# A change to a kernel

A Trainium2 kernel in raw Bass. Each change is traced through the code before it is run; then its result is given, and at the end why.

## The inputs

From the reference program:

~~~python
kernel_name = 'mk_cond_resid_d4_seqx_r8_d8b294'
~~~

The reference program's inputs, by name, type and shape:

~~~text
x: float32 [8, 128, 128]
cond_8: float32 [8, 8]
L0_cond_W_base: float32 [128, 128]
L0_cond_b_base: float32 [128]
L0_cond_As: float32 [8, 16, 128]
L0_cond_Bs: float32 [8, 128, 16]
L1_cond_weight: float32 [8, 128, 128]
L1_cond_mask: float32 [128, 128]
L1_cond_bias: float32 [128]
L2_cond_skill_gate: float32 [8, 128, 512]
L2_cond_skill_up: float32 [8, 128, 512]
L2_cond_skill_down: float32 [8, 512, 128]
L2_cond_shared_gate: float32 [128, 512]
L2_cond_shared_up: float32 [128, 512]
L2_cond_shared_down: float32 [512, 128]
L3_cond_W_up: float32 [8, 256, 128]
L3_cond_b_up: float32 [8, 256]
L3_cond_W_gate: float32 [8, 256, 128]
L3_cond_b_gate: float32 [8, 256]
L3_cond_W_down: float32 [8, 128, 256]
L3_cond_b_down: float32 [8, 128]
~~~

## The kernel

This version passes the check below. Parts that the changes do not touch are left out, as marked.

~~~python
import concourse.bass as bass
from concourse import mybir
from contextlib import ExitStack
B, S, C = 8, 128, 128
E = 8
R = 16
I = 512
H = 256
T = I // 128
HC = H // 128
OL = E * C // 128
OH = C // OL
HALF = B // 2
N = HALF * S
Q = N // 2
TOP_K = 2
SCALING = 32.0 / R
STOP_SCALE = 1.0 / 12
# ... lines 19 to 25 stand in the diff
REST_PARTS = [(sum(_WIDTHS[:n]), width) for n, width in enumerate(_WIDTHS)]
REST = sum(_WIDTHS)
WARM = 6
def build(nc, x, head, rest_in, shared, skill, layer3, out):
    fp32, fp32r, i32 = mybir.dt.float32, mybir.dt.float32r, mybir.dt.int32
    ALU, ACT, AX = mybir.AluOpType, mybir.ActivationFunctionType, mybir.AxisListType
    ctx = ExitStack()
    with ctx:
        ctx.enter_context(nc.allow_non_contiguous_dma(reason="columns of biases"))
        def sb(name, shape, dt=fp32):
# ... lines 36 to 41 stand in the diff
        m2 = sb("m2", [128, B])
        eq = sb("eq", [128, B, E])
        val = sb("val", [128, B, E])
        val2 = sb("val2", [128, B, E])
        rank = sb("rank", [128, TOP_K, B])
        hot1 = sb("hot1", [128, B, E])
        rest = sb("rest", [128, B, E])
        chosen = sb("chosen", [128, B * TOP_K], i32)
# ... lines 50 to 65 left out
        rest_sb = sb("rest_sb", [128, REST + OL * C])
        base_t, mask_t, b0col, b1col, bias3 = (rest_sb[:, at:at + n] for at, n in REST_PARTS)
        bias_t = bias3.rearrange("p (n e) -> p n e", e=E)
        base_i = sb("base_i", [128, C])
        zeros = nc.const_aps.tensor(0.0, [128, 128], fp32)
        p1 = sb("p1", [C, B, C])
        b_mix = sb("b_mix", [128, B, C])
        p0 = sb("p0", [C, B, C])
        x_t = sb("x_t", [C, B * S])
# ... lines 75 to 97 stand in the diff
        bank = [ctx.enter_context(nc.psum_tensor(f"bank{n}", [128, 512], fp32)) for n in range(8)]
        g_ps, u_ps = bank[0:2], bank[2:4]
# ... lines 100 to 106 stand in the diff
        head_in, rest_landed = sem("head_in"), sem("rest_landed")
        x_loaded = sem("x_loaded")
        mix1_ready = sem("mix1_ready")
# ... lines 110 to 119 stand in the diff
        consts = sem("consts")
        base_ready = sem("base_ready")
        dve_step = sem("dve_step")
        routed, shifted_ready, expo_ready = sem("routed"), sem("shifted_ready"), sem("expo_ready")
        b_mixed, b_mixed2, p0_done, p0_ready = sem("b_mixed"), sem("b_mixed2"), sem("p0_done"), sem("p0_ready")
        p1_done, p1_ready = sem("p1_done"), sem("p1_ready")
        x1_done, x1_ready = sem("x1_done"), sem("x1_ready")
        x2_done, x2_ready = sem("x2_done"), sem("x2_ready")
        g_done, u_done, gelu_ready, hid_ready, down_done = (
# ... lines 129 to 134 stand in the diff
        out_done, out_ready = sem("out_done"), sem("out_ready")
        def columns(b):
            return bass.DynSlice(b * S, S)
        def at_least(v, n):
            return not isinstance(v, int) or v >= n
        def is_last(b):
            return isinstance(b, int) and b == B - 1
        def out_bank(b):
            return bank[0] if is_last(b) else bank[6]
        def up3_ps(b, c):
            return (bank[3], bank[2])[c] if is_last(b) else bank[7]
        def gate3_ps(b, c):
# ... lines 147 to 165 stand in the diff
            for q in range(2):
                sp.wait_ge(stored[q], 16 * (B // 2))
        with nc.Block() as block:
            @block.sync
            def _(sp):
                sp.dma_start(head_sb[:, :], head[:, :]).then_inc(head_in, 16)
                sp.dma_start(rest_sb[:, :], rest_in[:, :]).then_inc(rest_landed, 16)
                sp.dma_start(x_t[:, :], x[:, :]).then_inc(x_loaded, 16)
# ... lines 174 to 221 stand in the diff
            def _(pool):
                pool.memset(ident[:, :], 0.0).then_inc(pool_step, 1)
                pool.wait_ge(pool_step, 1)
                pool.affine_select(out=ident[:, :], in_=ident[:, :], compare_op=ALU.not_equal, fill=1.0, base=0,
# ... lines 226 to 231 left out
                pool.tensor_tensor(base_i[:, :], base_t, ident[:, :], ALU.add).then_inc(base_ready, 1)
                def shared_low_part(n):
                    pool.wait_ge(sh_high, n + 1)
                    pool.tensor_tensor(shared_l[:, n, :], shared_sb[:, n, :], shared_h[:, n, :].bitcast(fp32),
                                       ALU.subtract).then_inc(sh_low, 1)
                pool.wait_ge(val2_ready, 1)
                shared_low_part(0)
                shared_low_part(1)
                pool.wait_ge(ranked, 1)
                pool.tensor_scalar(chosen[:, :].rearrange("p (b k) -> p k b", k=TOP_K), rank[:, :, :], -1.0, float(E),
# ... lines 242 to 259 stand in the diff
                act.wait_ge(head_in, 16)
                for b in range(HALF, B):
                    act.activation(b_mix[:, b, :], b_sb, ACT.Copy, scale=wcol[:, b:b + 1]).then_inc(b_mixed2, 1)
                act.dma_start(shared_sb[:, 0:2, :], shared[:, 0:2, :]).then_inc(gate_up_in, 16)
                act.dma_start(shared_sb[:, 2, :], shared[:, 2, :]).then_inc(shared_down_in, 16)
                def round_shared(n):
                    act.wait_ge(gate_up_in if n < 2 else shared_down_in, 16)
                    act.activation(shared_h[:, n, :], shared_sb[:, n, :], ACT.Copy).then_inc(sh_high, 1)
                def stream1(n):
                    act.wait_ge(x1_done, n + 1)
                    act.activation(x1_t[:, Q * n:Q * (n + 1)], x1_ps[n][:, 0:Q], ACT.Identity, bias=b0col).then_inc(x1_ready, 1)
# ... lines 271 to 277 left out
                act.activation(expo_all[:, :], shifted_all[:, :], ACT.Exp).then_inc(expo_ready, 1)
                act.preload_act_table(ACT.Gelu_apprx_tanh)
                def gelu_step(k, n, ps):
                    act.wait_ge(g_done, k + 1)
# ... lines 282 to 290 stand in the diff
                        act.activation(silu3[:, q, c, :], up3_ps(b, c)[:, S * c:S * (c + 1)], ACT.Silu,
# ... lines 292 to 312 stand in the diff
                        act.wait_ge(down_done, k - 2)
                    act.activation(hid_h[:, k % 3, :], hid[:, k % 2, :], ACT.Copy).then_inc(hid_high, 1)
                gelu_step(0, 0, shg_ps[0])
# ... lines 316 to 326 stand in the diff
                add_bias3(B - 2, 0)
                add_bias3(B - 1, 1)
            @block.vector
            def _(dve):
# ... lines 331 to 344 left out
                for b in range(HALF):
                    dve.tensor_scalar(b_mix[:, b, :], b_sb, wcol[:, b:b + 1], None, ALU.mult).then_inc(b_mixed, 1)
                dve.wait_ge(dve_step, steps[0])
                dve.tensor_tensor(mix1[:, :].rearrange("p (b o) -> p b o", o=OH), delta[:, :].unsqueeze(1).broadcast_to([128, B, OH]),
                                  wcol.unsqueeze(2).broadcast_to([128, B, OH]), ALU.mult).then_inc(mix1_ready, 1)
                then(dve.reduce_max(m1[:, :], cond3, axis=AX.X))
                dve.tensor_tensor(shifted, cond3, over_e(m1[:, :]), ALU.subtract).then_inc(shifted_ready, 1)
                def weights0(h):
# ... lines 353 to 355 left out
                    dve.scalar_tensor_tensor(p0[:, HALF * h:HALF * (h + 1), :], bank[3 + h][:, :].rearrange("c (b o) -> c b o", o=C),
                                             SCALING, base_i[:, :].unsqueeze(1).broadcast_to([C, HALF, C]),
                                             ALU.mult, ALU.add).then_inc(p0_ready, 1)
                def weights1(h):
# ... lines 360 to 363 left out
                    dve.tensor_tensor(
# ... lines 365 to 367 left out
                        .broadcast_to([128, OL // 2, B, OH]), ALU.mult).then_inc(p1_ready, 1)
# ... lines 369 to 393 left out
                def stream2(dst, done, first, last, ps):
                    if dst is x2_h:
                        dve.wait_ge(x2_done, last)
                    dve.scalar_tensor_tensor(dst[:, Q * first:Q * last], ps, b1col, x1_t[:, Q * first:Q * last],
                                             ALU.add, ALU.add).then_inc(done, 1)
                def stream2_rest(h):
                    dve.wait_ge(x2_ready, 2 + h)
                    dve.tensor_tensor(x2_l[:, N * h:N * (h + 1)], x2_t[:, N * h:N * (h + 1)],
                                      x2_h[:, N * h:N * (h + 1)].bitcast(fp32), ALU.subtract).then_inc(x2_low, 1)
# ... lines 403 to 430 left out
                def weight_part():
                    settled()
                    mark(dve.tensor_scalar(wpart[:, :, :], wnorm[:, :, :], 1.0 - STOP_SCALE, None, ALU.mult))
                def expert_weights():
                    settled()
                    mark(dve.scalar_tensor_tensor(wsel[:, :].rearrange("p (b k) -> p b k", k=TOP_K), wnorm[:, :, :],
                                                  STOP_SCALE, wpart[:, :, :], ALU.mult, ALU.add))
                def bias_columns():
                    n = 2 * HC + 1
# ... lines 440 to 452 stand in the diff
                        dve.scalar_tensor_tensor(hid[:, n, :], gelu[:, n, :], wsel[:, bass.DynSlice(weight, 1)],
                                                 u_ps[n][:, :], ALU.mult, ALU.mult).then_inc(hid_ready, 1)
                def add_shared(h):
# ... lines 456 to 491 stand in the diff
                    for c in range(HC):
                        dve.scalar_tensor_tensor(gate3[:, c, :], gate3_ps(b, c)[:, S * c:S * (c + 1)],
                                                 bsel[:, HC + c, bass.DynSlice(b, 1)], half3[:, c, :],
                                                 ALU.add, ALU.mult).then_inc(gate3_ready, 1)
                def silu_gate3(b, q):
                    dve.wait_ge(gate3_ready, HC * (b + 1))
# ... lines 498 to 504 stand in the diff
                        if c == 0 or is_last(b):
                            dve.wait_ge(gate3_done, HC * b + (c + 1 if is_last(b) else HC))
                        dve.wait_ge(silu3_ready, HC * (b - (B - 2)) + c + 1)
                        if c == 0:
                            dve.wait_ge(out_done, b - 1)
# ... lines 510 to 530 stand in the diff
                first_share()
                hidden(2, 0)
                second_share()
                hidden(3, 1)
                share_sum()
                hidden(4, 0)
                share_scale()
                hidden(5, 1)
                norm_shares()
                hidden(6, 0)
                weight_part()
# ... lines 542 to 560 stand in the diff
                result_sum(B - 1, 1)
            @block.tensor
            def _(pe):
                for _ in range(WARM):
                    pe.matmul(bank[6][:, 0:128], zeros, zeros, start=True, stop=True)
                def mix0(first, last, mixed, count):
                    pe.wait_ge(mixed, count)
                    if first == 0:
                        pe.wait_ge(head_in, 16)
                    h, at = first // HALF, first % HALF
                    mm = pe.matmul(bank[3 + h][:, C * at:C * (at + last - first)], a_sb,
                                   b_mix[:, first:last, :].rearrange("p b o -> p (b o)"), start=True, stop=True)
                    if last % HALF == 0:
                        mm.then_inc(p0_done, 1)
                def mix1_part(begin, end):
                    for a in range(begin, end):
                        h, n = a // (OL // 2), a % (OL // 2)
                        mm = pe.matmul(bank[5 + h][:, 128 * n:128 * (n + 1)], rest_sb[:, REST + C * a:REST + C * (a + 1)], mix1[:, :], start=True, stop=True)
                        if n == OL // 2 - 1:
                            mm.then_inc(p1_done, 1)
                def product0(h):
                    pe.wait_ge(p0_ready, h + 1)
                    pe.wait_ge(x_loaded, 16)
                    for n in range(HALF):
                        b = HALF * h + n
                        mm = pe.matmul(x1_ps[b // 2][:, S * (b % 2):S * (b % 2 + 1)], p0[:, b, :], x_t[:, columns(b)],
                                       start=True, stop=True)
                        if b % 2 == 1:
                            mm.then_inc(x1_done, 1)
                def product1(h):
                    pe.wait_ge(p1_ready, 2)
                    for n in range(HALF):
# ... lines 593 to 595 left out
                        ps = x2_ps[n // 2][:, S * (n % 2):S * (n % 2 + 1)] if h == 0 else bank[4][:, S * n:S * (n + 1)]
                        mm = pe.matmul(ps, p1[:, b, :], x1_t[:, columns(b)], start=True, stop=True)
                        if n % 2 == 1:
                            mm.then_inc(x2_done, 1)
# ... lines 600 to 612 left out
                def shared_high(k, m):
                    h, t = k // T, k % T
                    ps, _ = shared_ps(k, m)
                    if m == 0 and k >= 3:
                        pe.wait_ge(hid_ready, k - 2)
# ... lines 618 to 624 left out
                def shared_middle(k, m):
                    h, t = k // T, k % T
                    ps, _ = shared_ps(k, m)
                    if k == 0:
                        pe.wait_ge(sh_low, m + 1)
                    pe.matmul(ps[:, :], shared_l[:, m, 128 * t:128 * (t + 1)], x2_h[:, N * h:N * (h + 1)], start=False, stop=False)
                def shared_low(k, m):
                    h, t = k // T, k % T
                    ps, done = shared_ps(k, m)
                    if m == 0 and t == 0:
                        pe.wait_ge(x2_low, h + 1)
                    pe.matmul(ps[:, :], shared_h[:, m, 128 * t:128 * (t + 1)], x2_l[:, N * h:N * (h + 1)], start=False, stop=True).then_inc(done, 1)
                def shared_down(k):
                    h, t, n = k // T, k % T, k % 3
                    pe.wait_ge(hid_high, k + 1)
                    if k == 0:
                        pe.wait_ge(sh_low, 3)
# ... lines 642 to 644 left out
                    pe.matmul(sh_acc[h][:, :], shared_h[:, 2, C * t:C * (t + 1)], hid_l[:, n, :], start=False, stop=(t == T - 1)
                              ).then_inc(down_done, 1)
                def gate_up(b, k):
                    step = NSH + TOP_K * b + k
                    w, landed, fill = pair_of(b, k)
                    pe.wait_ge(hid_ready, step - 1)
                    pe.wait_ge(landed, 16 * fill)
                    for n, (ps, done) in enumerate(((g_ps[k], g_done), (u_ps[k], u_done))):
                        for t in range(T):
# ... lines 654 to 722 stand in the diff
                shared_high(1, 1)
                shared_middle(0, 0)
                shared_middle(0, 1)
                shared_middle(1, 0)
                shared_middle(1, 1)
                shared_low(0, 0)
                shared_low(0, 1)
                shared_low(1, 0)
                shared_low(1, 1)
                for k in range(2, NSH):
# ... lines 733 to 735 left out
                    for m in range(2):
                        shared_low(k, m)
                    if k >= 3:
                        shared_down(k - 3)
                gate_up(0, 0)
                gate_up(0, 1)
# ... lines 742 to 757 stand in the diff
                product3(B - 2, 0, 0, 1)
                both_chunks3(B - 2, 0, 1)
                both_chunks3(B - 1, 1, 0)
                both_chunks3(B - 1, 1, 1)
                down3(B - 2, 0)
                down3(B - 1, 1)
        stores_landed(nc.sync)
def kernel(**inputs):
# ... lines 766 to 771 left out
    def gated(gate, up, down):
        lead = gate.shape[:-2]
        down = _np.swapaxes(down.reshape(*lead, T, 128, C), -3, -2).reshape(*lead, 128, I)
        return _np.stack([gate, up, down], axis=-2)
    def gated_twice(gate, up, down):
        plain = down.reshape(E, T, 128, C).transpose(0, 2, 1, 3).reshape(E, 128, I)
        by_quadrant = down.reshape(E, T, T, QUAD, C).transpose(0, 3, 1, 2, 4).reshape(E, 128, I)
        return _np.stack([plain, gate, up, by_quadrant], axis=2)
    up3, gate3 = (_np.swapaxes(of(name), 1, 2) for name in ("L3_cond_W_up", "L3_cond_W_gate"))
    down3 = of("L3_cond_W_down").reshape(E, C, HC, 128).transpose(0, 3, 2, 1).reshape(E, 128, H)
# ... lines 782 to 801 left out
        args.append(nc.dram_tensor(name, a.shape, _mybir.dt.from_np(a.dtype), kind="ExternalInput").ap())
# ... lines 803 to 805 left out
~~~

## The check

Each version is built for the chip and then run in the instruction-level simulator with its race detector on. The run must end, and the outputs must be finite and agree with the reference within bounds. A version can fail by a data race, a semaphore race, a deadlock, NaN or inf, wrong values, a read of memory that it has not written, or a refusal by the build. The simulator fills memory that was never written with NaN and refuses most reads of bytes that still belong to an earlier tile. The race detector takes semaphore waits and drains, with what follows from them, as order. Queue order serves between TensorE's matmuls and transposes, except in the row-tile case below; on another engine it does not order a compute instruction's write after an earlier compute instruction's read, whatever the distance. It also counts as data races, when nothing orders them, two engines on one PSUM bank and 32-partition quadrant, reads included; two matmuls from different row tiles of one tiling mode into one bank and quadrant; and two Pool instructions in which different Q7 cores both read or both write the same 16 partitions, the cores being counted from each operand's start partition. A wait on an engine's compute instruction covers its earlier compute instructions. Most reads of SBUF or PSUM bytes last written under another tensor's name are refused, padding included.

## Change 1, to the kernel above

~~~diff
--- before.py
+++ after.py
@@ -19,7 +19,8 @@
 NSH = 2 * T
 LOWEST = -3.0e38
 QUAD = 32
-FIRST, SECOND, THIRD = 4, 3, 3
+PAIRS, THIRD = 7, 3
+RING = 4
 TURNED = range(1, B - 1)
 HEAD = 2 * C + B + B * E
 _WIDTHS = [C, C, 1, 1, (2 * HC + 1) * E]
@@ -36,6 +37,10 @@
             return ctx.enter_context(nc.sbuf_tensor(name, shape, dt))
         def sem(name):
             return ctx.enter_context(nc.semaphore(name))
+        def both(rounded, plain, shape):
+            with nc.sbuf_tensor(rounded, shape, fp32r) as first:
+                pass
+            return first, sb(plain, shape)
         ident = sb("ident", [128, 128])
         rev = sb("rev", [128, E])
         m1 = sb("m1", [128, B])
@@ -75,23 +80,31 @@
         x1_t = sb("x1_t", [C, B * S])
         x2_t = sb("x2_t", [C, B * S])
         x2s = sb("x2s", [C, B * S])
-        shared_sb = sb("shared_sb", [128, 3, I])
-        shared_h, shared_l = sb("shared_h", [128, 3, I], fp32r), sb("shared_l", [128, 3, I], fp32r)
+        shared_h, home_h = both("shared_h", "home_h", [128, 3, I])
+        shared_l, home_l = both("shared_l", "home_l", [128, 3, I])
         x2_h, x2_l = sb("x2_h", [C, B * S], fp32r), sb("x2_l", [C, B * S], fp32r)
-        hid_h, hid_l = sb("hid_h", [128, 3, N], fp32r), sb("hid_l", [128, 3, N], fp32r)
-        first_w, second_w = sb("first_w", [128, FIRST, 3, I]), sb("second_w", [128, SECOND, 3, I])
-        wide_h, wide_l = sb("wide_h", [128, 2, 2, I], fp32r), sb("wide_l", [128, 2, 2, I], fp32r)
-        turned, hid_t = (a[:, :, :].rearrange("c (q b) o -> c q (b o)", q=2) for a in (p0, p1))
+        hid_h, home_hid = both("hid_h", "home_hid", [128, 3, N])
+        hid_l, late_w3 = both("hid_l", "late_w3", [128, 2 * 3, H])
+        hid_l = hid_l[:, :, :].rearrange("p n h -> p (n h)").rearrange("p (n i) -> p n i", n=3)
+        pair_low, pair_w = both("pair_low", "pair_w", [128, PAIRS, 3, I])
+        shared_low, shared_sb = both("shared_low", "shared_sb", [128, 3, I])
+        wide_h = sb("wide_h", [128, RING, 2, I], fp32r)
+        turned = [a[:, :, :].rearrange("c (j k) s -> c j k s", k=TOP_K) for a in (p0, p1)]
+        hid_t = [b_mix[:, :, :].rearrange("c (a k) s -> c a k s", k=TOP_K),
+                 x1_t[:, :].rearrange("c (a k s) -> c a k s", k=TOP_K, s=S)]
         gelu = sb("gelu", [128, 2, N])
         hid = sb("hid", [128, 2, N])
         w3 = sb("w3", [128, THIRD, 3, H])
+        homes = [pair_w[:, n, :, :] for n in range(PAIRS)] + [a[:, :, :] for a in (shared_sb, home_h, home_l, home_hid)]
+        lows = [pair_low[:, n, :, :] for n in range(PAIRS)] + [a[:, :, :] for a in (shared_low, shared_h, shared_l, hid_h)]
+        w3_homes = [w3[:, n, :, :] for n in range(THIRD)] + [late_w3[:, 3 * n:3 * (n + 1), :] for n in range(2)]
         bias_hot = sb("bias_hot", [128, 2 * HC + 1, B, E])
         bsel = sb("bsel", [128, 2 * HC + 1, B])
-        x3_t = sb("x3_t", [C, 2, S])
+        half_bias = sb("half_bias", [128, HC, B])
+        x3_t = sb("x3_t", [C, 4, S])
         x3b = sb("x3b", [C, 2, S])
         silu3 = sb("silu3", [128, 2, HC, S])
         half3 = sb("half3", [128, HC, S])
-        tanh3 = sb("tanh3", [128, HC, S])
         gate3 = sb("gate3", [128, HC, S])
         hid3 = sb("hid3", [128, 2, HC, S])
         out_sb = sb("out_sb", [C, 2, S])
@@ -100,7 +113,7 @@
         shg_ps = [bank[0], bank[1], bank[6]]
         def shu_ps(k):
             return bank[7] if k == 2 else (bank[2], bank[3], bank[4])[k % 3]
-        acc_ps = bank[4]
+        tanh3 = bank[7][:, HC * S:2 * HC * S].rearrange("p (c s) -> p c s", c=HC)
         x1_ps = [bank[0], bank[1], bank[2], bank[7]]
         x2_ps = [bank[3], bank[5]]
         sh_acc = [bank[5], bank[7]]
@@ -110,10 +123,10 @@
         gate_up_in, shared_down_in = sem("gate_up_in"), sem("shared_down_in")
         sh_high, sh_low = sem("sh_high"), sem("sh_low")
         x2_high, x2_low, hid_high, hid_low = sem("x2_high"), sem("x2_low"), sem("hid_high"), sem("hid_low")
-        first_in, second_in = [sem(f"first_in{n}") for n in range(FIRST)], [sem(f"second_in{n}") for n in range(SECOND)]
+        pair_in = [sem(f"pair_in{n}") for n in range(len(homes))]
         wide_high, wide_low = sem("wide_high"), sem("wide_low")
         turned_ready, swapped = sem("turned_ready"), [sem(f"swapped{n}") for n in range(2)]
-        w3_in = [sem(f"w3_in{n}") for n in range(THIRD)]
+        w3_in = [sem(f"w3_in{n}") for n in range(len(w3_homes))]
         stored = [sem(f"stored{n}") for n in range(2)]
         pool_step = sem("pool_step")
         val2_ready, ranked = sem("val2_ready"), sem("ranked")
@@ -129,6 +142,7 @@
             sem("g_done"), sem("u_done"), sem("gelu_ready"), sem("hid_ready"), sem("down_done"))
         x2s_ready = sem("x2s_ready")
         x3_ready = sem("x3_ready")
+        bias_ready = sem("bias_ready")
         up3_done, gate3_done, half3_ready, tanh3_ready, gate3_ready, hid3_ready = (
             sem("up3_done"), sem("gate3_done"), sem("half3_ready"), sem("tanh3_ready"), sem("gate3_ready"), sem("hid3_ready"))
         silu3_ready, x3b_ready = sem("silu3_ready"), sem("x3b_ready")
@@ -147,19 +161,19 @@
             return (bank[1], bank[4])[c] if is_last(b) else bank[5]
         def fills(b, q):
             return (b - q) // 2 + 1
+        def acc_ps(b):
+            return bank[0] if is_last(b) else bank[4]
         def pair_of(b, k):
-            return (first_w[:, b % FIRST, :, :], first_in[b % FIRST], b // FIRST + 1) if k == 0 else (
-                second_w[:, b % SECOND, :, :], second_in[b % SECOND], b // SECOND + 1)
-        def is_turned(b, k):
-            return k == 0 and b in TURNED
-        down_order = [(0, 0)]
-        for b in range(1, B):
-            down_order += [(b - 1, 1)] + [(b - 1, 0)] * (b - 1 in TURNED) + [(b, 0)] * (b not in TURNED)
-        down_order += [(B - 1, 1)]
+            p = TOP_K * b + k
+            return homes[p % len(homes)], pair_in[p % len(homes)], p // len(homes) + 1
+        def low_of(b, k):
+            return lows[(TOP_K * b + k) % len(homes)]
+        def third_of(b):
+            return w3_homes[b % len(w3_homes)], w3_in[b % len(w3_homes)], b // len(w3_homes) + 1
+        def ring_at(b, k):
+            return TOP_K * (b - TURNED[0]) + k
         def down_at(b, k):
-            return NSH + down_order.index((b, k)) + 1
-        def both_down(b):
-            return max(down_at(b, 0), down_at(b, 1))
+            return NSH + TOP_K * b + k + 1
         def swaps(b):
             return len([a for a in TURNED if a <= b and a % 2 == b % 2])
         def stores_landed(sp):
@@ -174,48 +188,78 @@
                 sp.wait_ge(routed, 1)
                 def expert(b, k):
                     return sp.value_load(chosen[0:1, bass.DynSlice(TOP_K * b + k, 1)], min_val=0, max_val=E - 1)
-                def load_pair(b, k, e, used=None):
+                def load_pair(b, k, e):
                     w, landed, _ = pair_of(b, k)
-                    if used is not None:
-                        sp.wait_ge(down_done, used)
-                    part = 1 if is_turned(b, k) else 0
+                    part = 1 if b in TURNED else 0
                     sp.dma_start(w, skill[bass.DynSlice(e, 1), :, part:part + 3, :].rearrange("o p n i -> (o p) n i")).then_inc(landed, 16)
                 def swap(b):
                     q = b % 2
-                    sp.wait_ge(turned_ready, b - TURNED[0] + 1)
+                    sp.wait_ge(turned_ready, TOP_K * (b - TURNED[0] + 1))
                     if b - 2 in TURNED:
-                        sp.wait_ge(down_done, down_at(b - 2, 0))
+                        sp.wait_ge(down_done, down_at(b - 2, 1))
                     for a in range(T):
-                        sp.dma_start(hid_t[:, q, S * a:S * (a + 1)], turned[QUAD * a:QUAD * (a + 1), q, :]).then_inc(swapped[q], 16)
+                        sp.dma_start(hid_t[q][:, a, :, :], turned[q][QUAD * a:QUAD * (a + 1), :, :, :]).then_inc(swapped[q], 16)
                 def load_w3(b, e, used=None):
                     if used is not None:
                         sp.wait_ge(out_done, used)
-                    sp.dma_start(w3[:, b % THIRD, :, :], layer3[bass.DynSlice(e, 1), :, :, :].rearrange("o p n h -> (o p) n h")
-                                 ).then_inc(w3_in[b % THIRD], 16)
+                    w, landed, _ = third_of(b)
+                    sp.dma_start(w, layer3[bass.DynSlice(e, 1), :, :, :].rearrange("o p n h -> (o p) n h")).then_inc(landed, 16)
                 def store(b, q):
                     sp.wait_ge(out_ready, b + 1)
                     sp.dma_start(out[bass.DynSlice(b, 1), :, :].rearrange("o c s -> (o c) s"),
                                  out_sb[:, q, :]).then_inc(stored[q], 16)
-                for b in range(FIRST):
-                    first = expert(b, 0)
-                    load_pair(b, 0, first)
-                    if b < SECOND:
-                        load_pair(b, 1, expert(b, 1))
-                    if b < THIRD:
-                        load_w3(b, first)
-                load_pair(FIRST, 0, expert(FIRST, 0), down_at(0, 0))
-                for b in range(1, B):
-                    at2, at1, at3 = b - 1 + SECOND, b - 1 + FIRST, b - 2 + THIRD
-                    if b in TURNED:
-                        swap(b)
-                    if at2 < B:
-                        load_pair(at2, 1, expert(at2, 1), down_at(b - 1, 1))
-                    if b >= 2 and at1 < B:
-                        load_pair(at1, 0, expert(at1, 0), down_at(b - 1, 0))
-                    if b >= 2 and at3 < B:
-                        load_w3(at3, expert(at3, 0), b - 1)
-                    if b >= 2:
-                        store(b - 2, b % 2)
+                picked = {}
+                def pick(b, k):
+                    picked[b, k] = expert(b, k)
+                def load(b, k):
+                    load_pair(b, k, picked[b, k])
+                pick(0, 0)
+                load(0, 0)
+                pick(0, 1)
+                load(0, 1)
+                pick(1, 0)
+                load(1, 0)
+                load_w3(0, picked[0, 0])
+                for b, k in ((1, 1), (2, 0), (2, 1), (3, 0)):
+                    pick(b, k)
+                    load(b, k)
+                pick(3, 1)
+                sp.wait_ge(sh_low, 3)
+                load(3, 1)
+                load_w3(1, picked[1, 0])
+                load_w3(2, picked[2, 0])
+                for b in range(4, B):
+                    pick(b, 0)
+                    pick(b, 1)
+                sp.wait_ge(down_done, NSH)
+                load(4, 0)
+                load(4, 1)
+                load_w3(3, picked[3, 0])
+                swap(1)
+                load(5, 0)
+                sp.wait_ge(down_done, down_at(0, 0))
+                load(5, 1)
+                load_w3(4, picked[4, 0])
+                swap(2)
+                sp.wait_ge(down_done, down_at(0, 1))
+                load(6, 0)
+                load_w3(5, picked[5, 0], 1)
+                store(0, 0)
+                swap(3)
+                sp.wait_ge(down_done, down_at(1, 0))
+                load(6, 1)
+                sp.wait_ge(down_done, down_at(1, 1))
+                load(7, 0)
+                swap(4)
+                sp.wait_ge(down_done, down_at(2, 0))
+                load(7, 1)
+                swap(5)
+                load_w3(6, picked[6, 0], 2)
+                store(1, 1)
+                swap(6)
+                load_w3(7, picked[7, 0], 3)
+                for b in range(2, B - 2):
+                    store(b, b % 2)
                 store(B - 2, 0)
                 store(B - 1, 1)
             @block.gpsimd
@@ -242,18 +286,29 @@
                                    ALU.mult, ALU.add).then_inc(routed, 1)
                 pool.wait_ge(x2_low, 1)
                 shared_low_part(2)
-                for k in range(NSH):
+                def wide_low_part(b, k, m):
+                    w, _, _ = pair_of(b, k)
+                    pool.wait_ge(wide_high, 2 * ring_at(b, k) + m + 1)
+                    pool.tensor_tensor(low_of(b, k)[:, m, :], w[:, m, :], wide_h[:, ring_at(b, k) % RING, m, :].bitcast(fp32),
+                                       ALU.subtract).then_inc(wide_low, 1)
+                def hidden_low_part(k):
                     pool.wait_ge(hid_high, k + 1)
                     pool.tensor_tensor(hid_l[:, k % 3, :], hid[:, k % 2, :], hid_h[:, k % 3, :].bitcast(fp32),
                                        ALU.subtract).then_inc(hid_low, 1)
-                for n, b in enumerate(TURNED):
-                    w, _, _ = pair_of(b, 0)
-                    for m in range(2):
-                        if m == 0 and b - 2 in TURNED:
-                            pool.wait_ge(u_done, NSH + TOP_K * (b - 2) + 1)
-                        pool.wait_ge(wide_high, 2 * n + m + 1)
-                        pool.tensor_tensor(wide_l[:, b % 2, m, :], w[:, m, :], wide_h[:, b % 2, m, :].bitcast(fp32),
-                                           ALU.subtract).then_inc(wide_low, 1)
+                for k in range(4):
+                    hidden_low_part(k)
+                wide_low_part(1, 0, 0)
+                hidden_low_part(4)
+                wide_low_part(1, 0, 1)
+                hidden_low_part(5)
+                wide_low_part(1, 1, 0)
+                hidden_low_part(6)
+                hidden_low_part(7)
+                wide_low_part(1, 1, 1)
+                for b in TURNED[1:]:
+                    for k in range(TOP_K):
+                        for m in range(2):
+                            wide_low_part(b, k, m)
             @block.scalar
             def _(act):
                 act.preload_act_table(ACT.Exp)
@@ -282,9 +337,19 @@
                     if at_least(k, 2):
                         act.wait_ge(hid_ready, k - 1)
                     act.activation(gelu[:, n, :], ps[:, :], ACT.Gelu_apprx_tanh).then_inc(gelu_ready, 1)
+                def halve3(b):
+                    act.wait_ge(bias_ready, 1)
+                    act.wait_ge(up3_done, HC * (b + 1))
+                    if at_least(b, 1):
+                        act.wait_ge(gate3_ready, HC * b)
+                    for c in range(HC):
+                        act.activation(half3[:, c, :], up3_ps(b, c)[:, S * c:S * (c + 1)], ACT.Identity,
+                                       bias=half_bias[:, c, b:b + 1], scale=0.5).then_inc(half3_ready, 1)
                 def tanh_step(b):
                     act.wait_ge(half3_ready, HC * (b + 1))
-                    act.activation(tanh3[:, :, :], half3[:, :, :], ACT.Tanh).then_inc(tanh3_ready, 1)
+                    if at_least(b, 1):
+                        act.wait_ge(hid3_ready, HC * b)
+                    act.activation(tanh3, half3[:, :, :], ACT.Tanh).then_inc(tanh3_ready, 1)
                 def silu_step(b, q):
                     for c in range(HC):
                         act.wait_ge(up3_done, HC * b + c + 1)
@@ -292,21 +357,21 @@
                                        bias=bsel[:, c, b:b + 1]).then_inc(silu3_ready, 1)
                 def add_bias3(b, q):
                     act.wait_ge(x3_ready, b + 1)
-                    act.activation(x3b[:, q, :], x3_t[:, q, :], ACT.Identity, bias=bsel[:, 2 * HC, b:b + 1]).then_inc(x3b_ready, 1)
-                def round_first(b):
-                    w, landed, fill = pair_of(b, 0)
-                    act.wait_ge(landed, 16 * fill)
-                    if b - 2 in TURNED:
-                        act.wait_ge(u_done, NSH + TOP_K * (b - 2) + 1)
-                    for m in range(2):
-                        act.activation(wide_h[:, b % 2, m, :], w[:, m, :], ACT.Copy).then_inc(wide_high, 1)
-                def batch(b, last=True):
-                    gelu_step(NSH + TOP_K * b, 0, g_ps[0])
-                    if b + 1 in TURNED:
-                        round_first(b + 1)
-                    gelu_step(NSH + TOP_K * b + 1, 1, g_ps[1])
-                    if last:
-                        tanh_step(b - 1)
+                    act.activation(x3b[:, q, :], x3_t[:, b % 4, :], ACT.Identity, bias=bsel[:, 2 * HC, b:b + 1]).then_inc(x3b_ready, 1)
+                def round_part(b, k, m):
+                    w, landed, fill = pair_of(b, k)
+                    if m == 0:
+                        act.wait_ge(landed, 16 * fill)
+                        if ring_at(b, k) >= RING:
+                            act.wait_ge(u_done, NSH + TOP_K * (b - 2) + k + 1)
+                    act.activation(wide_h[:, ring_at(b, k) % RING, m, :], w[:, m, :], ACT.Copy).then_inc(wide_high, 1)
+                def round_batch(b):
+                    for k in range(TOP_K):
+                        for m in range(2):
+                            round_part(b, k, m)
+                def gelus(b):
+                    for k in range(TOP_K):
+                        gelu_step(NSH + TOP_K * b + k, k, g_ps[k])
                 def round_hidden(k):
                     act.wait_ge(hid_ready, k + 1)
                     if k >= 3:
@@ -316,11 +381,29 @@
                 for k in range(1, NSH):
                     gelu_step(k, k % 2, shg_ps[k % 3])
                     round_hidden(k - 1)
+                    if k >= 4:
+                        round_part(1, (k - 4) // 2, (k - 4) % 2)
                 round_hidden(NSH - 1)
-                batch(0, last=False)
-                for b in range(1, B - 1):
-                    batch(b)
-                batch(B - 1, last=False)
+                gelus(0)
+                round_batch(2)
+                gelus(1)
+                round_batch(3)
+                halve3(0)
+                tanh_step(0)
+                gelus(2)
+                round_batch(4)
+                gelus(3)
+                round_batch(5)
+                gelus(4)
+                round_batch(6)
+                halve3(1)
+                tanh_step(1)
+                for b in range(5, B):
+                    gelus(b)
+                    halve3(b - 3)
+                    tanh_step(b - 3)
+                halve3(B - 3)
+                tanh_step(B - 3)
                 act.preload_act_table(ACT.Silu)
                 silu_step(B - 2, 0)
                 silu_step(B - 1, 1)
@@ -440,13 +523,14 @@
                     then(dve.tensor_tensor(bias_hot[:, :, :, :], bias_t.unsqueeze(2).broadcast_to([128, n, B, E]),
                                            hot1[:, :, :].unsqueeze(1).broadcast_to([128, n, B, E]), ALU.mult))
                     then(dve.reduce_sum(bsel[:, :, :], bias_hot[:, :, :, :], axis=AX.X))
+                    dve.tensor_scalar(half_bias[:, :, :], bsel[:, 0:HC, :], 0.5, None, ALU.mult).then_inc(bias_ready, 1)
                 def hidden(k, n, weight=None):
                     dve.wait_ge(gelu_ready, k + 1)
                     dve.wait_ge(u_done, k + 1)
                     if 2 <= k < NSH + 2:
                         dve.wait_ge(hid_low, k - 1)
-                    elif k >= NSH + 2 and not (n == 0 and (k - NSH) // TOP_K - 1 in TURNED):
-                        dve.wait_ge(down_done, down_at((k - NSH) // TOP_K - 1, n))
+                    elif NSH + 2 <= k < NSH + 4:
+                        dve.wait_ge(down_done, down_at(0, n))
                     if weight is None:
                         dve.tensor_tensor(hid[:, n, :], gelu[:, n, :], shu_ps(k)[:, :], ALU.mult).then_inc(hid_ready, 1)
                     else:
@@ -456,36 +540,29 @@
                     dve.wait_ge(down_done, T * (h + 1))
                     dve.tensor_tensor(x2s[:, N * h:N * (h + 1)], sh_acc[h][:, :], x2_t[:, N * h:N * (h + 1)],
                                       ALU.add).then_inc(x2s_ready, 1)
-                def turn(b):
+                def turn(b, k):
                     q = b % 2
-                    dve.wait_ge(hid_ready, NSH + TOP_K * b + 1)
+                    dve.wait_ge(hid_ready, NSH + TOP_K * b + k + 1)
                     if b - 2 in TURNED:
                         dve.wait_ge(swapped[q], 16 * T * swaps(b - 2))
-                    dve.transpose(turned[:, q, :], hid[:, 0, :]).then_inc(turned_ready, 1)
-                def residual(b, q):
-                    dve.wait_ge(down_done, both_down(b))
-                    if at_least(b, 2):
-                        dve.wait_ge(out_ready, b - 1)
-                    dve.tensor_tensor(x3_t[:, q, :], acc_ps[:, 0:S], x2s[:, columns(b)], ALU.add).then_inc(x3_ready, 1)
+                    dve.transpose(turned[q][:, :, k, :], hid[:, k, :].rearrange("p (j s) -> p j s", j=T)).then_inc(turned_ready, 1)
+                def residual(b):
+                    dve.wait_ge(down_done, down_at(b, 1))
+                    if at_least(b, 4):
+                        dve.wait_ge(out_ready, b - 3)
+                    dve.tensor_tensor(x3_t[:, b % 4, :], acc_ps(b)[:, 0:S], x2s[:, columns(b)], ALU.add).then_inc(x3_ready, 1)
                 def result(b, q):
                     dve.wait_ge(out_done, b + 1)
                     dve.wait_ge(x3_ready, b + 1)
                     if at_least(b, 2):
                         dve.wait_ge(stored[q], 16 * (fills(b, q) - 1))
                     dve.scalar_tensor_tensor(out_sb[:, q, :], out_bank(b)[:, 0:S], bsel[:, 2 * HC, bass.DynSlice(b, 1)],
-                                             x3_t[:, q, :], ALU.add, ALU.add).then_inc(out_ready, 1)
+                                             x3_t[:, b % 4, :], ALU.add, ALU.add).then_inc(out_ready, 1)
                 def result_sum(b, q):
                     dve.wait_ge(out_done, b + 1)
                     dve.wait_ge(x3b_ready, b - (B - 2) + 1)
                     dve.wait_ge(stored[q], 16 * (fills(b, q) - 1))
                     dve.tensor_tensor(out_sb[:, q, :], out_bank(b)[:, 0:S], x3b[:, q, :], ALU.add).then_inc(out_ready, 1)
-                def halve3(b):
-                    dve.wait_ge(up3_done, HC * (b + 1))
-                    if at_least(b, 1):
-                        dve.wait_ge(tanh3_ready, b)
-                    for c in range(HC):
-                        dve.tensor_scalar(half3[:, c, :], up3_ps(b, c)[:, S * c:S * (c + 1)], bsel[:, c, bass.DynSlice(b, 1)], 0.5,
-                                          ALU.add, ALU.mult).then_inc(half3_ready, 1)
                 def gated3(b):
                     dve.wait_ge(half3_ready, HC * (b + 1))
                     dve.wait_ge(gate3_done, HC * (b + 1))
@@ -498,7 +575,7 @@
                     if at_least(b, 2):
                         dve.wait_ge(out_done, b - 1)
                     dve.wait_ge(tanh3_ready, b + 1)
-                    dve.scalar_tensor_tensor(hid3[:, q, :, :], tanh3[:, :, :], 1.0, gate3[:, :, :],
+                    dve.scalar_tensor_tensor(hid3[:, q, :, :], tanh3, 1.0, gate3[:, :, :],
                                              ALU.add, ALU.mult).then_inc(hid3_ready, HC)
                 def gated_silu3(b, q):
                     for c in range(HC):
@@ -510,21 +587,13 @@
                         dve.scalar_tensor_tensor(hid3[:, q, c, :], gate3_ps(b, c)[:, S * c:S * (c + 1)],
                                                  bsel[:, HC + c, b:b + 1], silu3[:, q, c, :],
                                                  ALU.add, ALU.mult).then_inc(hid3_ready, 1)
-                def batch(b, q, before_last=True):
-                    hidden(NSH + TOP_K * b, 0, TOP_K * b)
+                def expert_hidden(b, k):
+                    hidden(NSH + TOP_K * b + k, k, TOP_K * b + k)
                     if b in TURNED:
-                        turn(b)
-                    if b - 1 in TURNED:
-                        hidden(NSH + TOP_K * b + 1, 1, TOP_K * b + 1)
-                        residual(b - 1, 1 - q)
-                    else:
-                        residual(b - 1, 1 - q)
-                        hidden(NSH + TOP_K * b + 1, 1, TOP_K * b + 1)
-                    if before_last:
-                        result(b - 2, q)
-                    halve3(b - 1)
-                    gated3(b - 1)
-                    silu_gate3(b - 1, 1 - q)
+                        turn(b, k)
+                def layer3(b):
+                    gated3(b)
+                    silu_gate3(b, b % 2)
                 hidden(0, 0)
                 stream2_rest(1)
                 hidden(1, 1)
@@ -542,19 +611,37 @@
                 hidden(7, 1)
                 expert_weights()
                 settled()
-                hidden(NSH, 0, 0)
+                expert_hidden(0, 0)
+                expert_hidden(0, 1)
                 add_shared(0)
+                expert_hidden(1, 0)
+                add_shared(1)
+                residual(0)
+                expert_hidden(1, 1)
                 bias_columns()
-                hidden(NSH + 1, 1, 1)
-                add_shared(1)
-                batch(1, 1, before_last=False)
-                for b in range(2, B - 1):
-                    batch(b, b % 2)
-                hidden(NSH + TOP_K * (B - 1), 0, TOP_K * (B - 1))
-                hidden(NSH + TOP_K * (B - 1) + 1, 1, TOP_K * (B - 1) + 1)
-                residual(B - 2, 0)
+                layer3(0)
+                expert_hidden(2, 0)
+                expert_hidden(2, 1)
+                expert_hidden(3, 0)
+                result(0, 0)
+                expert_hidden(3, 1)
+                residual(1)
+                expert_hidden(4, 0)
+                expert_hidden(4, 1)
+                residual(2)
+                layer3(1)
+                for b in range(5, B):
+                    expert_hidden(b, 0)
+                    expert_hidden(b, 1)
+                    result(b - 4, b % 2)
+                    residual(b - 2)
+                    layer3(b - 3)
+                gated3(B - 3)
+                residual(B - 2)
+                silu_gate3(B - 3, 1)
+                result(B - 4, 0)
                 result(B - 3, 1)
-                residual(B - 1, 1)
+                residual(B - 1)
                 gated_silu3(B - 2, 0)
                 gated_silu3(B - 1, 1)
                 result_sum(B - 2, 0)
@@ -654,69 +741,58 @@
                             mm = pe.matmul(ps[:, S * t:S * (t + 1)], w[:, 1 + n, 128 * t:128 * (t + 1)], x2_t[:, columns(b)],
                                            start=True, stop=True)
                         mm.then_inc(done, 1)
-                def gate_up_wide(b):
-                    step, n, q = NSH + TOP_K * b, b - TURNED[0], b % 2
-                    pe.wait_ge(hid_ready, step - 1)
-                    for m, (ps, done) in enumerate(((g_ps[0], g_done), (u_ps[0], u_done))):
+                def gate_up_wide(b, k):
+                    n = ring_at(b, k)
+                    pe.wait_ge(hid_ready, NSH + TOP_K * b + k - 1)
+                    for m, (ps, done) in enumerate(((g_ps[k], g_done), (u_ps[k], u_done))):
                         pe.wait_ge(wide_high, 2 * n + m + 1)
-                        pe.matmul(ps[:, :], x2_h[:, S * b:S * (b + 1)], wide_h[:, q, m, :], start=True, stop=False)
-                        pe.matmul(ps[:, :], x2_l[:, S * b:S * (b + 1)], wide_h[:, q, m, :], start=False, stop=False)
+                        pe.matmul(ps[:, :], x2_h[:, S * b:S * (b + 1)], wide_h[:, n % RING, m, :], start=True, stop=False)
+                        pe.matmul(ps[:, :], x2_l[:, S * b:S * (b + 1)], wide_h[:, n % RING, m, :], start=False, stop=False)
                         pe.wait_ge(wide_low, 2 * n + m + 1)
-                        pe.matmul(ps[:, :], x2_h[:, S * b:S * (b + 1)], wide_l[:, q, m, :], start=False, stop=True).then_inc(done, 1)
+                        pe.matmul(ps[:, :], x2_h[:, S * b:S * (b + 1)], low_of(b, k)[:, m, :], start=False, stop=True).then_inc(done, 1)
                 def down(b, k):
                     w, _, _ = pair_of(b, k)
-                    q, opens, part = b % 2, down_at(b, k) < down_at(b, 1 - k), 2 if is_turned(b, k) else 0
-                    if is_turned(b, k):
-                        pe.wait_ge(swapped[q], 16 * T * swaps(b))
-                        by_chunk = hid_t[:, q, :].rearrange("p (a t s) -> p t a s", a=T, s=QUAD)
+                    part = 2 if b in TURNED else 0
+                    if b in TURNED:
+                        pe.wait_ge(swapped[b % 2], 16 * T * swaps(b))
+                        by_chunk = hid_t[b % 2][:, :, k, :].rearrange("p a (t s) -> p t a s", s=QUAD)
                     else:
                         pe.wait_ge(hid_ready, NSH + TOP_K * b + k + 1)
                         by_chunk = hid[:, k, :].rearrange("p (t a s) -> p t a s", a=T, s=QUAD)
-                    if opens and b >= 1:
+                    if k == 0 and b >= 1 and not is_last(b):
                         pe.wait_ge(x3_ready, b)
                     for t in range(T):
-                        mm = pe.matmul(acc_ps[:, 0:S].rearrange("p (a s) -> p a s", s=QUAD), w[:, part, C * t:C * (t + 1)], by_chunk[:, t, :, :],
-                                       start=(opens and t == 0), stop=(not opens and t == T - 1))
+                        mm = pe.matmul(acc_ps(b)[:, 0:S].rearrange("p (a s) -> p a s", s=QUAD), w[:, part, C * t:C * (t + 1)], by_chunk[:, t, :, :],
+                                       start=(k == 0 and t == 0), stop=(k == 1 and t == T - 1))
                     mm.then_inc(down_done, 1)
                 def product3(b, q, n, c):
+                    w, landed, fill = third_of(b)
                     if n == 0 and c == 0:
                         pe.wait_ge(x3_ready, b + 1)
-                        pe.wait_ge(w3_in[b % THIRD], 16 * (b // THIRD + 1))
+                        pe.wait_ge(landed, 16 * fill)
                         if not at_least(b, 1):
                             pe.wait_ge(x2s_ready, 2)
                     if c == 0 and at_least(b, 1) and not is_last(b):
                         pe.wait_ge((half3_ready, gate3_ready)[n], HC * b)
                     ps, done = ((up3_ps(b, c), up3_done), (gate3_ps(b, c), gate3_done))[n]
-                    pe.matmul(ps[:, S * c:S * (c + 1)], w3[:, b % THIRD, n, 128 * c:128 * (c + 1)],
-                              x3_t[:, q, :], start=True, stop=True).then_inc(done, 1)
+                    pe.matmul(ps[:, S * c:S * (c + 1)], w[:, n, 128 * c:128 * (c + 1)],
+                              x3_t[:, b % 4, :], start=True, stop=True).then_inc(done, 1)
                 def both_chunks3(b, q, n):
                     for c in range(HC):
                         product3(b, q, n, c)
                 def down3(b, q):
-                    out_ps = out_bank(b)
+                    out_ps, (w, _, _) = out_bank(b), third_of(b)
                     for c in range(HC):
                         if c == 0 or is_last(b):
                             pe.wait_ge(hid3_ready, HC * b + (c + 1 if is_last(b) else HC))
                         if c == 0 and at_least(b, 1) and not is_last(b):
                             pe.wait_ge(out_ready, b)
-                        mm = pe.matmul(out_ps[:, 0:S], w3[:, b % THIRD, 2, C * c:C * (c + 1)], hid3[:, q, c, :],
+                        mm = pe.matmul(out_ps[:, 0:S], w[:, 2, C * c:C * (c + 1)], hid3[:, q, c, :],
                                        start=(c == 0), stop=(c == HC - 1))
                     mm.then_inc(out_done, 1)
-                def batch(b, q, before_last=True):
-                    if b in TURNED:
-                        gate_up_wide(b)
-                    else:
-                        gate_up(b, 0)
-                    down(b - 1, 1)
-                    gate_up(b, 1)
-                    if b - 1 in TURNED:
-                        down(b - 1, 0)
-                    if before_last:
-                        down3(b - 2, q)
-                    both_chunks3(b - 1, 1 - q, 0)
-                    both_chunks3(b - 1, 1 - q, 1)
-                    if b not in TURNED:
-                        down(b, 0)
+                def layer3(b):
+                    both_chunks3(b, b % 2, 0)
+                    both_chunks3(b, b % 2, 1)
                 shared_high(0, 0)
                 shared_high(0, 1)
                 shared_high(1, 0)
@@ -742,16 +818,42 @@
                 shared_down(NSH - 3)
                 shared_down(NSH - 2)
                 shared_down(NSH - 1)
+                gate_up_wide(1, 0)
                 down(0, 0)
-                batch(1, 1, before_last=False)
-                for b in range(2, B - 1):
-                    batch(b, b % 2)
+                down(0, 1)
+                gate_up_wide(1, 1)
+                layer3(0)
+                gate_up_wide(2, 0)
+                gate_up_wide(2, 1)
+                gate_up_wide(3, 0)
+                down3(0, 0)
+                gate_up_wide(3, 1)
+                down(1, 0)
+                down(1, 1)
+                gate_up_wide(4, 0)
+                gate_up_wide(4, 1)
+                down(2, 0)
+                down(2, 1)
+                layer3(1)
+                for b in range(5, B - 1):
+                    gate_up_wide(b, 0)
+                    gate_up_wide(b, 1)
+                    down3(b - 4, b % 2)
+                    down(b - 2, 0)
+                    down(b - 2, 1)
+                    layer3(b - 3)
                 gate_up(B - 1, 0)
+                gate_up(B - 1, 1)
+                down3(B - 5, 1)
+                down(B - 3, 0)
+                down(B - 3, 1)
+                layer3(B - 4)
+                down(B - 2, 0)
+                layer3(B - 3)
                 down(B - 2, 1)
-                gate_up(B - 1, 1)
-                down(B - 2, 0)
+                down3(B - 4, 0)
+                down(B - 1, 0)
                 down3(B - 3, 1)
-                down(B - 1, 0)
                 product3(B - 2, 0, 0, 0)
                 down(B - 1, 1)
                 pe.wait_ge(silu3_ready, 1)
~~~

### Trace

1. Hunks in order.
- Constants: `PAIRS, THIRD = 7, 3`, `RING = 4`.
- New helper `both`: an fp32r tensor is allocated and freed, then a plain fp32 tensor of the same shape is allocated.
- Buffers: the pairs `shared_h/home_h`, `shared_l/home_l`, `hid_h/home_hid`, `hid_l/late_w3`, `pair_low/pair_w`, `shared_low/shared_sb`. `wide_h` has 4 slots. `turned` lies in `p0`, `p1`; `hid_t` in `b_mix`, `x1_t`. There are 11 `homes` and `lows`, 5 `w3_homes`, `half_bias`, and `x3_t` with 4 slots.
- `tanh3` moves to `bank[7]` columns 256:512.
- Semaphores `pair_in`, `w3_in` (5), `bias_ready`.
- Index helpers: `acc_ps(b)`, `pair_of`, `low_of`, `third_of`, `ring_at`, `down_at = NSH + 2b + k + 1`.
- SP: hand-ordered loads, swaps, stores.
- Pool: `wide_low_part` writes `low_of(b, k)`.
- ACT: `halve3` moves here, `round_part` is new, new order.
- DVE: `half_bias`, changed `hidden` waits, `turn(b, k)`, `residual(b)`, new order.
- PE: `gate_up_wide(b, k)`, `down`, `third_of`, new order.

2. Does SBUF hold it? If each `both` pair shares one address: `pair_w` 7×6 KiB = 42, five more pairs 30, `wide_h` 4×2×512×4 B = 16, `w3` 9, `x2_h`/`x2_l` 8, four stream buffers 16, `p0`/`p1`/`b_mix` 12, `gelu`/`hid` 8, small tiles near 20. About 160 KiB against about 208 usable. The Trainium skill does not say where a tensor allocated after a free lands; the design rests on the shared address.

3. Names on aliased bytes: is each read under the name of the last write?
- Slot p<7: DMA writes parts 0..2 as `pair_w`; ACT reads part m as `pair_w`; Pool reads `w[:, m, :]` and writes `pair_low` in place after `wide_high`; PE reads `low_of` after `wide_low`; `down` reads part 2, still `pair_w`.
- (0,0), (0,1) are not turned, so all three parts stay `pair_w`. (7,0), (7,1) are p=14, 15, slots 3, 4: a full DMA rewrites them as `pair_w` before `gate_up(7, k)` reads parts 1, 2 and `down` part 0.
- Slot 7: `shared_sb` is loaded by (3,1) after `sh_low >= 3`, which covers the Pool reads and, through `sh_high`, the ACT reads.
- Slots 8, 9: `home_h`, `home_l` load after `down_done >= NSH` (8), the last `shared_down`, PE's last read of `shared_h`/`shared_l`. Slot 10 (`home_hid`, p=10) and `late_w3` come after the same wait; the Pool reads of `hid_h` precede it through `hid_low`, if `shared_down` waits on it in lines 642 to 644, which are left out.
All names are consistent.

4. Slot reuse. (5,1): p=11, slot 0, waits `down_at(0,0)` = 9. (6,0): slot 1, 10. (6,1): slot 2, formerly (1,0), 11. (7,0): slot 3, 12. (7,1): slot 4, formerly (2,0), 13. Each `down` of a turned batch follows its `gate_up_wide` on PE, which waited on `wide_low`; those of batch 0 follow `gate_up`. `down_done` increments in order (0,0), (0,1), …, (6,0), (6,1), (7,0), (7,1), matching `down_at`. `load_w3(5,…,1)`, `(6,…,2)`, `(7,…,3)` reuse slots 0, 1, 2 after `down3(0..2)`.

5. The `wide_h` ring. `round_part` with `ring_at >= 4` waits `u_done >= NSH + 2(b-2) + k + 1`; for (3,0) that is 11, the u product of (1,0). That matmul waited `wide_low`, which covers Pool's read of `wide_h` too. `wide_high` and `wide_low` both rise in ring order 2n+m+1.

6. `hid` reuse, with no `down_done` wait for k ≥ 12. `hidden(12, 0)` overwrites what `turn(1,0)` read on the same engine. Between them `layer3(0)` needs `residual(0)`, which does not cover `turn(1,1)`. The chain is sought for `hidden(13,1)` after `turn(1,1)`, and for `hidden(14,0)` after `turn(2,0)`.
- `hidden(14, 0)` waits `gelu_ready >= 15` and `u_done >= 15`.
- `gelu_step(14)` waits `g_done >= 15` and `hid_ready >= 13`. `gate_up_wide(3,0)` waits `hid_ready >= 13`.
- `hid_ready` 13 comes from `hidden(12,0)`, which precedes `turn(2,0)` in DVE order. It does not cover the transpose.

7. Other routes for `hidden(14,0)`. DVE order: `hidden(12,0)`, `turn(2,0)`, `hidden(13,1)`, `turn(2,1)`, `hidden(14,0)`. The waits between them:
- `hidden(13,1)` waits on `gelu_ready` 14 and `u_done` 14, issued from `hid_ready` 12.
- `turn(2,1)` waits `hid_ready >= NSH + 4 + 1 + 1` = 14, incremented by `hidden(13,1)`. A wait on an engine's compute instruction covers its earlier compute instructions, and `turn(2,0)` is earlier than `hidden(13,1)`. So `hidden(14,0)` is ordered after `turn(2,0)`; the suspicion of step 6 closes for k=0.

8. The k=1 case. `hidden(15,1)` overwrites what `turn(2,1)` read. Between them `turn(3,0)` waits `hid_ready >= 15`, from `hidden(14,0)`, later than `turn(2,1)`. Covered. The same holds for `hidden(13,1)` via `turn(2,0)`, for `hidden(12,0)` via `turn(1,1)`, and for `hidden(22,0)` via `turn(6,1)`. For `hidden(23,1)` after `turn(6,1)` there is no turn at b=7. Between them stand `result(2,0)`, `residual(4)`, `layer3(3)`: `silu_gate3(3)` waits `gate3_ready >= 8`, from `gated3(3)` on DVE, after `turn(6,1)`. Ordered.

9. `bank[7]` shared: `up3` in columns 0:256, `tanh3` in 256:512, same quadrants.
- ACT `halve3(b)` reads, ACT `tanh_step(b)` writes: one engine.
- DVE `silu_gate3(b)` reads `tanh3` after `tanh3_ready`.
- PE `product3(b+1, n=0, c=0)` writes `bank[7]` after `x3_ready >= b+2` and `half3_ready >= 2(b+1)`. It must follow `silu_gate3(b)`.
- b+1=1: `layer3(1)` needs `residual(1)`, after DVE `layer3(0)`. Covered.
- b+1=2: PE `layer3(2)` waits `x3_ready >= 3`; `residual(2)` precedes DVE `layer3(1)`. But `down3(1,1)` stands earlier on PE and waits `hid3_ready >= 4`. Covered. Likewise `down3(2)` before `layer3(3)` and `down3(3)` before `layer3(4)`.
- b+1=5: the PE tail is `layer3(B-4)`, `down(6,0)`, `layer3(B-3)`, `down(6,1)`, `down3(B-4,0)`. `down3(4)` now comes after `layer3(5)`.

10. Following `layer3(5)` on PE. Its up product waits `x3_ready >= 6`, `landed`, `half3_ready >= 10`.
- DVE order at b=7: `residual(5)`, then `layer3(4)` = `gated3(4)`, `silu_gate3(4)`. So `x3_ready` 6 precedes both.
- `half3_ready >= 10` is `halve3(4)`; `tanh_step(4)` follows it on ACT, waiting the same count, and writes `bank[7]`.
- `down(6,0)` waits `swapped[0]` and `x3_ready >= 6`; the swap follows `turn(6,1)`, far earlier.
Nothing orders PE's write of `up3(5)` into `bank[7]` against ACT's `tanh_step(4)` write or DVE's `silu_gate3(4)` read of that bank. The gate product's `gate3_ready >= 10` comes after the up matmuls. The Trainium skill, PSUM — Partial Sum Buffer, states that two engines on one bank and quadrant collide even at disjoint columns.

11. Further on `bank[7]`: `halve3(5)` waits `gate3_ready >= 10` (`gated3(4)`), and reads the bank unordered against `silu_gate3(4)`, an ACT read against a DVE read. For earlier b, `up3_done` carries the `down3` chain.

12. Remaining places. `acc_ps(7)` = `bank[0]`: `down(7,0)` waits `hid_ready >= 23`, covering `gelu_step(22)`. `half_bias` is read after `bias_ready`. SP's `swap(6)` needs `down_at(4,1)`, issued after `gate_up_wide(6,·)`, whose loads precede; no wait cycle appears. ACT writing fp32 to PSUM and DVE with one PSUM tensor input are legal.

13. Weighing. The aliasing of step 2 carries some build or stale-name risk, but the printed lines are consistent. The missing order on `bank[7]` in steps 10 and 11 holds on every schedule, since no semaphore chain links those accesses. The forecast is a data race, a PSUM bank conflict near batch 5's layer-3 product.

Verdict before the run: it fails with a data race (chance of passing: 7 in 100).

### Result

The version failed with a data race.

~~~text
PsumBankConflict: PSUM bank conflict (core 0): Activation WRITE(bank7) and the earlier PE WRITE(bank7) both use PSUM bank 7, partitions 0-31, and nothing orders them: the earlier instruction is PE instruction #292 and engine Activation is only synchronized with PE instructions through #284.
Prior Instruction I-1473 :  PE Matmult out=[dt.float32@bank7_set+128:[[512, 128], [1, 128]]] in=[dt.float32@x3_t_set+128:[[512, 128], [1, 128]], dt.float32@w3_set+128:[[2304, 128], [1, 128]]] start_tensor_calc=True stop_tensor_calc=True tile_size=(128, 128) tile_position=(0, 0)  update:S[up3_done]++1
Current Instruction I-690 : ACT Activation wait:S[hid3_ready]>=8 out=[dt.float32@bank7_set+256:[[512, 128], [1, 256]]] in=[dt.float32@half3_set:[[256, 128], [1, 256]], 0, 1, 0] func=ActivationFunctionType.Tanh  update:S[tanh3_ready]++1
~~~

## Trying a fix

Step 10 found this fault. The PE write is product3(5), n=0, c=1: x3_t_set+128 is slot 1 and w3_set+128 is slot 0. The ACT write is tanh_step(4), whose hid3_ready>=8 is HC * 4. The up product needs a wait covering silu_gate3(4), which also settles step 11.

~~~diff
--- before.py
+++ after.py
@@ -774,5 +774,5 @@
                             pe.wait_ge(x2s_ready, 2)
                     if c == 0 and at_least(b, 1) and not is_last(b):
-                        pe.wait_ge((half3_ready, gate3_ready)[n], HC * b)
+                        pe.wait_ge((hid3_ready, gate3_ready)[n], HC * b)
                     ps, done = ((up3_ps(b, c), up3_done), (gate3_ps(b, c), gate3_done))[n]
                     pe.matmul(ps[:, S * c:S * (c + 1)], w[:, n, 128 * c:128 * (c + 1)],
~~~

hid3_ready >= 10 comes from silu_gate3(4), which waited for tanh_step(4) and so for halve3(4). up3_done then carries this order to halve3(5) and gated3(5). For other b an earlier down3 already waited for as much. silu_gate3(4) needs only out_done 3 and layer3(4), both earlier on PE, so no cycle appears. The remaining risk is a later fault in the tail, in left-out lines or in the aliased names. Chance of passing: 77 in 100.

The patched version passed the check.

The run confirms that making the up product wait on `hid3_ready` removes the conflict, in the simulator, not on a chip. The patch cures the fault: only up product 5 gains order, and it gives up any overlap with `tanh_step(4)` and `silu_gate3(4)`. "needs only out_done 3 and layer3(4)" is false: before it, DVE also runs `result(3, 1)` (`out_done` 4) and `residual(5)` (`down_at(5, 1)`). Their PE work precedes `layer3(5)`, so no cycle follows.

## Why change 1 failed

The rule that decides it is the one step 10 takes from the Trainium skill, PSUM — Partial Sum Buffer: accesses by two engines to one bank and quadrant need order, even at disjoint columns. Before the change `tanh3` was an SBUF tensor, so the `half3_ready` wait sufficed. On a chip, where the two overlap, that page reports status 1004 and a mostly dropped ScalarE write (not run here).

The trace in hindsight. Steps 9 and 10 decided it.

Step 11's second conflict, `halve3(5)` against `silu_gate3(4)`, was not run alone. In the patched version `up3_done` carries the order to `halve3(5)`.

Step 2 assumed that `both` aliases, and step 3 rested on left-out lines of `shared_down`. The patched version keeps both and passes, which settles them for the simulator only.

The trace missed two likely same-engine races from the same tail order (not run alone): `halve3(5)` overwriting `half3` that `tanh_step(4)` read, and `gated3(5)` overwriting `gate3` that `silu_gate3(4)` read. The patched wait orders both, through `up3_done` and then `half3_ready`.

To carry over. When a scratch tensor moves into spare columns of a PSUM bank that matmuls write, check for every batch, the hand-ordered tail included, that waits order, directly or through a chain, every two accesses by different engines to one bank and 32-partition quadrant. This includes ScalarE against VectorE, and reads against reads.
